# Evacuation of the 3x3 convolution's PSUM banks on ScalarE: two bands of the second group drained by one instruction

A Trainium2 kernel in raw Bass, reviewed for correctness before it was run.

## The reference

~~~python
import numpy as np
import jax
import jax.numpy as jnp
def _softmax(x, axis=-1):
    return jax.nn.softmax(x, axis=axis)
def _gelu(x):
    return jax.nn.gelu(x, approximate=True)
def _silu(x):
    return jax.nn.silu(x)
def _sigmoid(x):
    return jax.nn.sigmoid(x)
def _layernorm(x, axis=-1, eps=1e-5):
    m = jnp.mean(x, axis=axis, keepdims=True)
    v = jnp.var(x, axis=axis, keepdims=True)
    return (x - m) / jnp.sqrt(v + eps)
def _scatter_add(tgt, idx, src, axis=0):
    return tgt.at[idx].add(src)
def _segment_sum(src, seg, n):
    return jax.ops.segment_sum(src, seg, n)
kernel_name = 'mk_conv_preact_d1_conv_nchw512_a931c7'
def setup_inputs(seed: int = 0):
    np.random.seed(seed)
    _w = jnp.asarray
    def _rec_inputs():
        import jax
        import jax.numpy as jnp
        _gk = jax.random.key(seed)
        x = -7.109e-05 + 0.9999 * jax.random.normal(jax.random.fold_in(_gk, 1), (8, 512, 128, 128), jnp.float32)
        return x
    x = _rec_inputs()
    def _L0_conv_setup():
        import jax, jax.numpy as jnp
        import numpy as np
        GROUPS = 32
        C = 512
        CG = C // GROUPS
        B, H, W = (8, 128, 128)
        EPS = 1e-05
        def _gn(x, w, b):
            m = jnp.mean(x, axis=(2, 3), keepdims=True)
            v = jnp.mean((x - m) ** 2, axis=(2, 3), keepdims=True)
            xn = (x - m) * jax.lax.rsqrt(v + EPS)
            return xn * w[None, :, None, None] + b[None, :, None, None]
        def _conv1x1(x, w, b):
            return jnp.einsum('nchw,oc->nohw', x, w) + b[None, :, None, None]
        key = jax.random.key(seed)
        ks = jax.random.split(key, 12)
        s = lambda k, shape: jax.random.normal(k, shape, dtype=jnp.float32) * 0.05
        return {'x': jax.random.normal(ks[0], (B, C, H, W), dtype=jnp.float32), 'w_cc': s(ks[1], (CG, 2 * CG)), 'b_cc': s(ks[2], (CG,)), 'gn1_w': jnp.ones((CG,), jnp.float32), 'gn1_b': jnp.zeros((CG,), jnp.float32), 'w_s1': s(ks[3], (CG, CG)), 'b_s1': s(ks[4], (CG,)), 'w_ph': s(ks[5], (CG, CG)), 'b_ph': s(ks[6], (CG,)), 'w_pw': s(ks[7], (CG, CG)), 'b_pw': s(ks[8], (CG,)), 'w_s3': s(ks[9], (CG, CG, 3, 3)), 'b_s3': s(ks[10], (CG,)), 'gn2_w': jnp.ones((CG,), jnp.float32), 'gn2_b': jnp.zeros((CG,), jnp.float32)}
    _L0_conv_all = _L0_conv_setup()
    _L0_conv_in = {k: v for k, v in _L0_conv_all.items() if k in ('w_cc', 'b_cc', 'gn1_w', 'gn1_b', 'w_s1', 'b_s1', 'w_ph', 'b_ph', 'w_pw', 'b_pw', 'w_s3', 'b_s3', 'gn2_w', 'gn2_b', )}
    del _L0_conv_all
    return {
        "x": x,
        "L0_conv_w_cc": _L0_conv_in["w_cc"],
        "L0_conv_b_cc": _L0_conv_in["b_cc"],
        "L0_conv_gn1_w": _L0_conv_in["gn1_w"],
        "L0_conv_gn1_b": _L0_conv_in["gn1_b"],
        "L0_conv_w_s1": _L0_conv_in["w_s1"],
        "L0_conv_b_s1": _L0_conv_in["b_s1"],
        "L0_conv_w_ph": _L0_conv_in["w_ph"],
        "L0_conv_b_ph": _L0_conv_in["b_ph"],
        "L0_conv_w_pw": _L0_conv_in["w_pw"],
        "L0_conv_b_pw": _L0_conv_in["b_pw"],
        "L0_conv_w_s3": _L0_conv_in["w_s3"],
        "L0_conv_b_s3": _L0_conv_in["b_s3"],
        "L0_conv_gn2_w": _L0_conv_in["gn2_w"],
        "L0_conv_gn2_b": _L0_conv_in["gn2_b"],
    }
def reference(x, L0_conv_w_cc, L0_conv_b_cc, L0_conv_gn1_w, L0_conv_gn1_b, L0_conv_w_s1, L0_conv_b_s1, L0_conv_w_ph, L0_conv_b_ph, L0_conv_w_pw, L0_conv_b_pw, L0_conv_w_s3, L0_conv_b_s3, L0_conv_gn2_w, L0_conv_gn2_b):
    import jax
    import jax.numpy as jnp
    def _L0_conv_ref(x, w_cc, b_cc, gn1_w, gn1_b, w_s1, b_s1, w_ph, b_ph, w_pw, b_pw, w_s3, b_s3, gn2_w, gn2_b):
        import jax, jax.numpy as jnp
        import numpy as np
        GROUPS = 32
        C = 512
        CG = C // GROUPS
        B, H, W = (8, 128, 128)
        EPS = 1e-05
        def _gn(x, w, b):
            m = jnp.mean(x, axis=(2, 3), keepdims=True)
            v = jnp.mean((x - m) ** 2, axis=(2, 3), keepdims=True)
            xn = (x - m) * jax.lax.rsqrt(v + EPS)
            return xn * w[None, :, None, None] + b[None, :, None, None]
        def _conv1x1(x, w, b):
            return jnp.einsum('nchw,oc->nohw', x, w) + b[None, :, None, None]
        b, c, h, w = x.shape
        gx = x.reshape(b * GROUPS, c // GROUPS, h, w)
        gap = jnp.mean(gx, axis=(2, 3), keepdims=True)
        gmp = jnp.max(gx, axis=(2, 3), keepdims=True)
        ch = _conv1x1(jnp.concatenate([gap, gmp], axis=1), w_cc, b_cc)
        channel_weight = jax.nn.sigmoid(_gn(ch, gn1_w, gn1_b))
        x_h = jnp.mean(gx, axis=3, keepdims=True)
        x_w = jnp.mean(gx, axis=2, keepdims=True).transpose(0, 1, 3, 2)
        hw = _conv1x1(jnp.concatenate([x_h, x_w], axis=2), w_s1, b_s1)
        xh, xw = (hw[:, :, :h], hw[:, :, h:])
        pos_h = jax.nn.sigmoid(_conv1x1(xh, w_ph, b_ph))
        pos_w = jax.nn.sigmoid(_conv1x1(xw.transpose(0, 1, 3, 2), w_pw, b_pw))
        sx = gx * pos_h * pos_w
        sx = jax.lax.conv_general_dilated(sx, w_s3, (1, 1), 'SAME', dimension_numbers=('NCHW', 'OIHW', 'NCHW')) + b_s3[None, :, None, None]
        spatial_weight = jax.nn.sigmoid(_gn(sx, gn2_w, gn2_b))
        out = gx * (channel_weight * spatial_weight)
        return out.reshape(b, c, h, w)
    def _gn(v, G=32, eps=1e-5):
        B_, C_, H_, W_ = v.shape
        g = v.reshape(B_, G, C_ // G, H_, W_)
        m = jnp.mean(g, axis=(2, 3, 4), keepdims=True)
        s = jnp.var(g, axis=(2, 3, 4), keepdims=True)
        return ((g - m) / jnp.sqrt(s + eps)).reshape(v.shape)
    def _ln_c(v, eps=1e-6):
        m = jnp.mean(v, axis=1, keepdims=True)
        s = jnp.var(v, axis=1, keepdims=True)
        return (v - m) / jnp.sqrt(s + eps)
    def _ln_t(v, eps=1e-5):
        m = jnp.mean(v, axis=-1, keepdims=True)
        s = jnp.var(v, axis=-1, keepdims=True)
        return (v - m) / jnp.sqrt(s + eps)
    def _to_tokens(v):
        B_, C_, H_, W_ = v.shape
        return v.reshape(B_, C_, H_ * W_).transpose(0, 2, 1)
    def _from_tokens(t, like):
        B_, C_, H_, W_ = like.shape
        return t.transpose(0, 2, 1).reshape(B_, C_, H_, W_)
    x = x + _L0_conv_ref(_gn(x), L0_conv_w_cc, L0_conv_b_cc, L0_conv_gn1_w, L0_conv_gn1_b, L0_conv_w_s1, L0_conv_b_s1, L0_conv_w_ph, L0_conv_b_ph, L0_conv_w_pw, L0_conv_b_pw, L0_conv_w_s3, L0_conv_b_s3, L0_conv_gn2_w, L0_conv_gn2_b)
    return x
_drawn_inputs = setup_inputs
def setup_inputs(seed=0):
    import zlib
    import numpy as np
    out = dict(_drawn_inputs(seed))
    spreads = {'L0_conv_gn1_w': (1.0, 0.2),
     'L0_conv_gn1_b': (0.0, 0.8),
     'L0_conv_gn2_w': (1.0, 0.6),
     'L0_conv_gn2_b': (0.0, 0.8)}
    factors = {'L0_conv_w_s1': 22.983,
     'L0_conv_b_s1': 8.0,
     'L0_conv_w_ph': 8.0,
     'L0_conv_b_ph': 8.0,
     'L0_conv_w_pw': 8.0,
     'L0_conv_b_pw': 8.0,
     'L0_conv_b_s3': 64.0}
    for name, (base, spread) in spreads.items():
        noise = np.random.default_rng([zlib.crc32(name.encode()), seed]).standard_normal(out[name].shape)
        drawn = base * np.exp(spread * noise) if base else spread * noise
        out[name] = jnp.asarray(drawn.astype(out[name].dtype))
    for name, factor in factors.items():
        out[name] = (out[name] * factor).astype(out[name].dtype)
    return out
~~~

## The kernel before

This version passed the check below.

~~~python
from contextlib import ExitStack
import concourse.bass as bass
from concourse import mybir
F32 = mybir.dt.float32
BF16 = mybir.dt.bfloat16
ALU = mybir.AluOpType
ACT = mybir.ActivationFunctionType
AX_X = mybir.AxisListType.X
P = 128
N, C, HT, W = 8, 512, 128, 128
CG = 16
RB = P // CG
NB = HT // RB
GROUPS = N * C // CG
PIX = HT * W
WP = W + 2
UNITS = GROUPS // 2
XS = 6
EPS = 1e-5
KW = 3
BB = 4
BANKS = NB // BB
PAIRS = RB // 2
QUAD = 2 * CG
ROW_TILE = P // 2
W_LOADS = 3
LATE = BANKS + 1 + 2 * RB
def conv_attention(nc, x, by_channel, same_channel, row_masks, out):
    x_g = x.rearrange("n (g c) (b r) w -> (n g) r c b w", c=CG, r=RB)
    out_g = out.rearrange("n (g c) (b r) w -> (n g) r c b w", c=CG, r=RB)
    with ExitStack() as ctx:
        def sb(name, shape, dt=F32):
            return ctx.enter_context(nc.sbuf_tensor(name, shape, dt))
        def psum(name, shape):
            return ctx.enter_context(nc.psum_tensor(name, shape, F32))
        def sem(name):
            return ctx.enter_context(nc.semaphore(name))
        xt = sb("xt", [P, XS, 2, NB, W])
        gated = sb("gated", [P, 2, 2, NB + 2, WP])
        sp_buf = sb("sp_buf", [P, 4, NB, W])
        junk = sb("junk", [P, 3, NB * W], BF16)
        weights = sb("weights", [P, by_channel.shape[1]])
        masks = sb("masks", [P, 3, RB])
        mask_pix = sb("mask_pix", [P, RB])
        W_conv = sb("W_conv", [P, KW, P])
        w_part = sb("w_part", [P, 2, KW, P])
        W_s1h = sb("W_s1h", [P, P])
        W_s1w = sb("W_s1w", [P, P])
        W_rows = sb("W_rows", [P, P])
        W_cols = sb("W_cols", [P, P])
        b_pos = sb("b_pos", [P, 2])
        W_ph = sb("W_ph", [P, P])
        W_pw = sb("W_pw", [P, P])
        W_gap = sb("W_gap", [P, P])
        W_gmp = sb("W_gmp", [P, P])
        W_gap_m = sb("W_gap_m", [P, P])
        W_ch_m = sb("W_ch_m", [P, P])
        M_all = sb("M_all", [P, P])
        M_chan = sb("M_chan", [P, P])
        S_chan = sb("S_chan", [P, P])
        sums = sb("sums", [P, 2, 2, NB])
        fold8 = sb("fold8", [P, 2, 8, W])
        fold4 = sb("fold4", [P, 2, 4, W])
        fold2 = sb("fold2", [P, 2, 2, W])
        W_rows_m = sb("W_rows_m", [P, P])
        W_cols_m = sb("W_cols_m", [P, P])
        mx = sb("mx", [P, 2, 2])
        all_in = sb("all_in", [P, XS, 4])
        late_in = sb("late_in", [P, 2, LATE])
        early_in = sb("early_in", [P, 2, 1 + BANKS])
        gmx = sb("gmx", [P, 2, 2])
        negm = sb("negm", [P, XS, 2])
        var_e = sb("var_e", [P, 2, 4])
        rstd = sb("rstd", [P, XS, 4])
        gate_h = sb("gate_h", [P, 2, 2, NB])
        gate_hr = sb("gate_hr", [P, 2, 2, NB])
        gate_w = sb("gate_w", [P, 2, 2, W])
        ch = sb("ch", [P, 4, 2])
        cgate = sb("cgate", [P, 2, 2])
        kfac = sb("kfac", [P, XS, 2])
        consts = sb("consts", [P, 9])
        share2 = sb("share2", [P, 4, BANKS])
        negm2 = sb("negm2", [P, 4])
        var2_e = sb("var2_e", [P, 4])
        rstd2 = sb("rstd2", [P, 4])
        scale2 = sb("scale2", [P, 4])
        bias2 = sb("bias2", [P, 4])
        conv_ps = psum("conv_ps", [P, BANKS, BB, W])
        norm_ps = psum("norm_ps", [P, 512])
        pos_ps = psum("pos_ps", [P, 512])
        gn2_ps = psum("gn2_ps", [P, 512])
        cw_ps = psum("cw_ps", [P, 512])
        w_in = sem("w_in")
        w_dve = sem("w_dve")
        w_pe = sem("w_pe")
        w_pool = sem("w_pool")
        x_in = [[sem(f"x_in{s}{j}") for j in range(2)] for s in range(XS)]
        stored = [sem(f"stored{s}") for s in range(4)]
        sums_done = sem("sums_done")
        tot_done = sem("tot_done")
        mx_done = sem("mx_done")
        mxx_done = sem("mxx_done")
        all_mm = sem("all_mm")
        negm_done = sem("negm_done")
        sq_done = sem("sq_done")
        var_done = sem("var_done")
        rstd_done = sem("rstd_done")
        fold8_done = sem("fold8_done")
        fold4_done = sem("fold4_done")
        fold2_done = sem("fold2_done")
        pos_mm = sem("pos_mm")
        gates_done = sem("gates_done")
        ghr_done = sem("ghr_done")
        gp_done = sem("gp_done")
        mod_done = sem("mod_done")
        conv_mm = sem("conv_mm")
        evac = sem("evac")
        bank_free = sem("bank_free")
        upper_mm = sem("upper_mm")
        upper_ready = sem("upper_ready")
        late_mm = sem("late_mm")
        early_mm = sem("early_mm")
        negm2_done = sem("negm2_done")
        sq2_done = sem("sq2_done")
        var2_done = sem("var2_done")
        rstd2_done = sem("rstd2_done")
        aff2 = sem("aff2")
        sig2 = sem("sig2")
        fin_a = sem("fin_a")
        one_plus = sem("one_plus")
        final = sem("final")
        gmx_done = sem("gmx_done")
        ch_mm = sem("ch_mm")
        ch_in = sem("ch_in")
        ch_var = sem("ch_var")
        ch_norm = sem("ch_norm")
        cgate_done = sem("cgate_done")
        kfac_done = sem("kfac_done")
        def row_partitions(r):
            at = QUAD * (r // 2) + r % 2
            return slice(at, QUAD * (r // 2 + 1), 2)
        ROW_ORDER = [r + half for r in range(RB // 2) for half in (0, RB // 2)]
        def later(n, first):
            return not isinstance(n, int) or n >= first
        def real(u):
            return not isinstance(u, int) or 0 <= u < UNITS
        def turns(eng, body):
            for t in range(1 - XS, UNITS + 1):
                body(t, t % XS, t // XS)
        def loads(k, q, d):
            return 16 * RB * (k + (q + d) // XS + 1)
        ends = [0]
        for k in (2 * CG, KW * 3 * CG, CG, CG, CG, len(_VECS)):
            ends.append(ends[-1] + k)
        wcc_rep, wconv_rep, ws1_rep, wph_rep, wpw_rep, vec = [
            weights[:, i:e] for i, e in zip(ends[:-1], ends[1:])]
        wcc_rep = wcc_rep.rearrange("p (s o) -> p s o", s=2)
        wconv_rep = wconv_rep.rearrange("p (kw kh o) -> p kw kh o", kw=KW, kh=3)
        V = {n: vec[:, i:i + 1] for i, n in enumerate(_VECS)}
        LATE_MEAN2 = slice(0, BANKS)
        LATE_VAR2 = slice(BANKS, BANKS + 1)
        MAXIMA = slice(BANKS + 1, LATE)
        EARLY_VAR2 = slice(2, 3)
        EARLY_MEAN2 = slice(3, 3 + BANKS)
        def after_late(t):
            return t + 4
        block = ctx.enter_context(nc.Block())
        @block.sync
        def _(sp):
            sp.dma_start(weights[:, :], by_channel).then_inc(w_in, 16)
            sp.dma_start(S_chan[:, :], same_channel).then_inc(w_in, 16)
            sp.dma_start(masks[:], row_masks).then_inc(w_in, 16)
            def body(t, q, k):
                def group(rows, n):
                    size = CG * PIX
                    at = n * size if isinstance(n, int) else sp.snap(n * size)
                    first = rows[0, 0]
                    return [bass.AP(tensor=first.tensor, offset=at + r * W, ap=[list(d) for d in first.ap])
                            for r in range(RB)]
                def load(v, vs, j):
                    if real(v):
                        come = group(x_g, 2 * v + j)
                        if later(v, XS):
                            sp.wait_ge(final, 2 * (v - XS) + j + 1)
                        for r in ROW_ORDER:
                            sp.dma_start(xt[row_partitions(r), vs, j], come[r]).then_inc(x_in[vs][j], 16)
                def store(u, s, j):
                    if real(u):
                        g = 2 * (s % 2) + j
                        to = group(out_g, 2 * u + j)
                        sp.wait_ge(final, 2 * u + j + 1)
                        for r in ROW_ORDER:
                            sp.dma_start(to[r], sp_buf[row_partitions(r), g]).then_inc(stored[g], 16)
                store(t - 1, (q - 1) % XS, 0)
                store(t - 1, (q - 1) % XS, 1)
                load(t + XS - 1, (q + XS - 1) % XS, 1)
            turns(sp, body)
            for g in range(4):
                sp.wait_ge(stored[g], 16 * RB * (GROUPS // 4))
        @block.gpsimd
        def _(pool):
            nc.gpsimd.memset(M_all[:, :], 1.0 / (CG * PIX)).then_inc(w_pool, 1)
            nc.gpsimd.memset(consts[:, 0:4], -0.5).then_inc(w_pool, 1)
            nc.gpsimd.memset(consts[:, 4:8], EPS).then_inc(w_pool, 1)
            nc.gpsimd.memset(consts[:, 8:9], 1.0).then_inc(w_pool, 1)
            nc.gpsimd.memset(var_e[:], 1.0).then_inc(w_pool, 1)
            nc.gpsimd.memset(all_in[:], 0.0).then_inc(w_pool, 1)
            nc.gpsimd.memset(late_in[:], 0.0).then_inc(w_pool, 1)
            pool.wait_ge(w_pool, 7)
            pool.wait_ge(w_in, 16 * W_LOADS)
            def rstd2_power(u, s, j):
                g = 2 * (s % 2) + j
                n = 2 * u + j
                pool.wait_ge(var2_done, n + 1)
                if later(n, 4):
                    pool.wait_ge(aff2, 2 * (n - 3))
                nc.gpsimd.tensor_tensor(rstd2[:, g:g + 1], var2_e[:, g:g + 1], consts[:, 0:1],
                                        ALU.pow).then_inc(rstd2_done, 1)
            def scaled_row_gate(u, s):
                pool.wait_ge(gates_done, 4 * u + 4)
                if later(u, 2):
                    pool.wait_ge(gp_done, 2 * (u - 1))
                nc.gpsimd.tensor_tensor(gate_hr[:, s % 2], gate_h[:, s % 2],
                                        rstd[:, s, 0:2].unsqueeze(2).to_broadcast([P, 2, NB]),
                                        ALU.mult).then_inc(ghr_done, 1)
            def gate_products(u, s, j):
                d = s % 2
                if j == 0:
                    pool.wait_ge(ghr_done, u + 1)
                if later(u, 2):
                    pool.wait_ge(conv_mm, 8 * (u - 2) + 4 * (j + 1))
                nc.gpsimd.tensor_tensor(gated[:, d, j, 1:1 + NB, 1:1 + W],
                                        gate_w[:, d, j].unsqueeze(1).to_broadcast([P, NB, W]),
                                        gate_hr[:, d, j].unsqueeze(2).to_broadcast([P, NB, W]),
                                        ALU.mult).then_inc(gp_done, 1)
            def fold_columns(u):
                pool.wait_ge(fold4_done, u + 1)
                if later(u, 1):
                    pool.wait_ge(pos_mm, u)
                nc.gpsimd.tensor_tensor(fold2[:], fold4[:, :, 0:2], fold4[:, :, 2:4], ALU.add).then_inc(fold2_done, 1)
            def channel_variance(u, s):
                pool.wait_ge(ch_in, 2 * u + 2)
                if later(u, 1):
                    pool.wait_ge(ch_norm, u)
                nc.gpsimd.tensor_tensor(ch[:, 1], ch[:, 0], ch[:, 0], ALU.subtract).then_inc(ch_var, 1)
                pool.wait_ge(ch_var, 3 * u + 1)
                nc.gpsimd.tensor_tensor(ch[:, 2], ch[:, 1], ch[:, 1], ALU.mult).then_inc(ch_var, 1)
                pool.wait_ge(ch_var, 3 * u + 2)
                if later(u, 1):
                    pool.wait_ge(rstd_done, u)
                nc.gpsimd.tensor_tensor(var_e[:, (s + 1) % 2, 2:4], ch[:, 2], consts[:, 4:6],
                                        ALU.add).then_inc(ch_var, 1)
            def channel_norm(u, s):
                pool.wait_ge(rstd_done, u + 2)
                if later(u, 1):
                    pool.wait_ge(cgate_done, u)
                nc.gpsimd.tensor_tensor(ch[:, 3], ch[:, 1], rstd[:, (s + 1) % XS, 2:4], ALU.mult).then_inc(ch_norm, 1)
            def rstd_power(u, s):
                if real(u):
                    pool.wait_ge(var_done, u + 1)
                if real(u - 1):
                    pool.wait_ge(ch_var, 3 * (u - 1) + 3)
                if later(u, XS):
                    pool.wait_ge(final, 2 * (u - XS) + 2)
                first = 0 if real(u) else 2
                nc.gpsimd.tensor_tensor(rstd[:, s, first:4], var_e[:, s % 2, first:4], consts[:, first:4],
                                        ALU.pow).then_inc(rstd_done, 1)
            def end_factor(u, s):
                pool.wait_ge(cgate_done, u + 1)
                if later(u, XS):
                    pool.wait_ge(final, 2 * (u - XS) + 2)
                nc.gpsimd.tensor_tensor(kfac[:, s], cgate[:, s % 2], rstd[:, s, 0:2], ALU.mult).then_inc(kfac_done, 1)
            def body(t, q, k):
                a, sa = t + 1, (q + 1) % XS
                b, sb_ = t - 1, (q - 1) % XS
                c, sc = t + 2, (q + 2) % XS
                if real(t):
                    channel_norm(t, q)
                if real(a):
                    scaled_row_gate(a, sa)
                    gate_products(a, sa, 0)
                if real(t):
                    end_factor(t, q)
                if real(a):
                    gate_products(a, sa, 1)
                if real(c):
                    fold_columns(c)
                if real(b):
                    rstd2_power(b, sb_, 0)
                if real(a):
                    channel_variance(a, sa)
                if real(b):
                    rstd2_power(b, sb_, 1)
                if real(c) or real(a):
                    rstd_power(c, sc)
            turns(pool, body)
        @block.scalar
        def _(act):
            act.wait_ge(w_in, 16 * W_LOADS)
            act.wait_ge(w_pool, 7)
            def first_group(v):
                size = 2 * CG * PIX
                at = v * size if isinstance(v, int) else act.snap(v * size)
                first = x_g[0, 0]
                return [bass.AP(tensor=first.tensor, offset=at + r * W, ap=[list(d) for d in first.ap])
                        for r in range(RB)]
            def load(v, vs, come, rows):
                if real(v):
                    if rows[0] == 0 and later(v, XS):
                        act.wait_ge(final, 2 * (v - XS) + 1)
                    for r in rows:
                        act.dma_start(xt[row_partitions(r), vs, 0], come[r]).then_inc(x_in[vs][0], 16)
            def evacuate(u, s, n):
                j, k = n // BANKS, n % BANKS
                g = 2 * (s % 2) + j
                act.wait_ge(conv_mm, 8 * u + n + 1)
                if k == 0:
                    if later(u, 2):
                        act.wait_ge(stored[g], 8 * RB * (u - s % 2))
                sums2 = late_in[:, s % 2, k:k + 1] if j == 0 else early_in[:, s % 2, 1 + k:2 + k]
                nc.scalar.activation(sp_buf[:, g, k * BB:(k + 1) * BB], conv_ps[:, k], ACT.Identity,
                                     bias=V["b_s3"], accum_out=sums2).then_inc(evac, 1)
            def square2(u, s, j):
                g = 2 * (s % 2) + j
                n = 2 * u + j
                if j == 0:
                    act.wait_ge(late_mm, after_late(u))
                    sums2 = gn2_ps[:, LATE_MEAN2]
                else:
                    act.wait_ge(early_mm, u + 1)
                    sums2 = cw_ps[:, EARLY_MEAN2]
                if later(n, 4):
                    act.wait_ge(sig2, n - 3)
                nc.scalar.activation(share2[:, g], sums2, ACT.Copy, scale=-1.0,
                                     accum_out=negm2[:, g:g + 1]).then_inc(negm2_done, 1)
                act.wait_ge(negm2_done, n + 1)
                act.wait_ge(evac, BANKS * (n + 1))
                if later(n, 1):
                    act.wait_ge(sq2_done, n)
                squares = early_in[:, s % 2, 0:1] if j == 0 else late_in[:, (s + 1) % 2, BANKS:BANKS + 1]
                nc.scalar.activation(junk[:, 2], sp_buf[:, g].rearrange("p b w -> p (b w)"), ACT.Square,
                                     bias=negm2[:, g:g + 1], accum_out=squares).then_inc(sq2_done, 1)
            def variance2(u, s, j):
                g = 2 * (s % 2) + j
                n = 2 * u + j
                if j == 0:
                    act.wait_ge(early_mm, u + 1)
                    squares2 = cw_ps[:, EARLY_VAR2]
                else:
                    act.wait_ge(late_mm, after_late(u + 1))
                    squares2 = gn2_ps[:, LATE_VAR2]
                if later(n, 4):
                    act.wait_ge(rstd2_done, n - 3)
                nc.scalar.activation(var2_e[:, g:g + 1], squares2, ACT.Identity,
                                     bias=consts[:, 4:5]).then_inc(var2_done, 1)
            def spatial_gate(u, s, j):
                g = 2 * (s % 2) + j
                n = 2 * u + j
                act.wait_ge(rstd2_done, n + 1)
                if later(n, 4):
                    act.wait_ge(sig2, n - 3)
                nc.scalar.activation(scale2[:, g:g + 1], rstd2[:, g:g + 1], ACT.Copy,
                                     scale=V["gn2_w"]).then_inc(aff2, 1)
                act.wait_ge(aff2, 2 * n + 1)
                nc.scalar.activation(bias2[:, g:g + 1], negm2[:, g:g + 1], ACT.Identity,
                                     scale=scale2[:, g:g + 1], bias=V["gn2_b"]).then_inc(aff2, 1)
                act.wait_ge(aff2, 2 * n + 2)
                act.wait_ge(sq2_done, n + 1)
                flat = sp_buf[:, g].rearrange("p b w -> p (b w)")
                nc.scalar.activation(flat, flat, ACT.Sigmoid, scale=scale2[:, g:g + 1],
                                     bias=bias2[:, g:g + 1]).then_inc(sig2, 1)
            def gate_plus_one(u, s, j):
                flat = sp_buf[:, 2 * (s % 2) + j].rearrange("p b w -> p (b w)")
                act.wait_ge(sig2, 2 * u + j + 1)
                act.wait_ge(kfac_done, u + 1)
                nc.scalar.activation(flat, flat, ACT.Identity, scale=kfac[:, s, j:j + 1],
                                     bias=consts[:, 8:9]).then_inc(one_plus, 1)
            def square1(u, s, j, come):
                if j == 0:
                    act.wait_ge(negm_done, u + 1)
                act.wait_ge(x_in[s][j], come)
                if later(u, 1):
                    act.wait_ge(sq_done, 2 * u + j - 1)
                nc.scalar.activation(junk[:, j], xt[:, s, j].rearrange("p b w -> p (b w)"), ACT.Square,
                                     bias=negm[:, s, j:j + 1], accum_out=all_in[:, (s + 1) % XS, j:j + 1]).then_inc(sq_done, 1)
            def gates(u, s):
                d = s % 2
                pos = pos_ps[:, 0:2 * (NB + W)].rearrange("p (j n) -> p j n", j=2)
                act.wait_ge(pos_mm, u + 1)
                act.wait_ge(rstd_done, u + 1)
                for j in range(2):
                    nc.scalar.activation(gate_h[:, d, j], pos[:, j, 0:NB], ACT.Sigmoid,
                                         scale=rstd[:, s, j:j + 1], bias=b_pos[:, 0:1]).then_inc(gates_done, 1)
                if later(u, 2):
                    act.wait_ge(gp_done, 2 * (u - 1))
                for j in range(2):
                    nc.scalar.activation(gate_w[:, d, j], pos[:, j, NB:NB + W], ACT.Sigmoid,
                                         scale=rstd[:, s, j:j + 1], bias=b_pos[:, 1:2]).then_inc(gates_done, 1)
            def channel_in(u, s):
                act.wait_ge(ch_mm, u + 1)
                if later(u, 1):
                    act.wait_ge(ch_var, 3 * u)
                for j in range(2):
                    nc.scalar.activation(ch[:, 0, j:j + 1], cw_ps[:, j:j + 1], ACT.Identity,
                                         scale=rstd[:, s, j:j + 1], bias=V["b_cc"]).then_inc(ch_in, 1)
            def channel_gate(u, s):
                act.wait_ge(ch_norm, u + 1)
                if later(u, 2):
                    act.wait_ge(kfac_done, u - 1)
                nc.scalar.activation(cgate[:, s % 2], ch[:, 3], ACT.Sigmoid, scale=V["gn1_w"],
                                     bias=V["gn1_b"]).then_inc(cgate_done, 1)
            def body(t, q, k):
                a, sa = t + 1, (q + 1) % XS
                b, sb_ = t - 1, (q - 1) % XS
                c, sc = t + 2, (q + 2) % XS
                v, vs = t + XS - 2, (q + XS - 2) % XS
                come = first_group(v) if real(v) else None
                if real(a):
                    gates(a, sa)
                if real(b):
                    evacuate(b, sb_, 7)
                if real(t):
                    channel_gate(t, q)
                if real(c):
                    square1(c, sc, 0, loads(k, q, 2))
                load(v, vs, come, (0, 4))
                if real(t):
                    evacuate(t, q, 0)
                if real(c):
                    square1(c, sc, 1, loads(k, q, 2))
                load(v, vs, come, (1, 5))
                if real(t):
                    evacuate(t, q, 1)
                if real(b):
                    variance2(b, sb_, 0)
                    square2(b, sb_, 1)
                load(v, vs, come, (2, 6))
                if real(t):
                    evacuate(t, q, 2)
                if real(a):
                    channel_in(a, sa)
                if real(b):
                    spatial_gate(b, sb_, 0)
                load(v, vs, come, (3, 7))
                if real(t):
                    evacuate(t, q, 3)
                    evacuate(t, q, 4)
                if real(t):
                    evacuate(t, q, 5)
                if real(b):
                    variance2(b, sb_, 1)
                if real(t):
                    square2(t, q, 0)
                if real(b):
                    spatial_gate(b, sb_, 1)
                    gate_plus_one(b, sb_, 1)
                if real(t):
                    evacuate(t, q, 6)
            turns(act, body)
        @block.vector
        def _(dve):
            made = [0]
            def link(ins):
                made[0] += 1
                ins.then_inc(w_dve, 1)
                dve.wait_ge(w_dve, made[0])
            dve.wait_ge(w_in, 16 * W_LOADS)
            def expand(dst, rep, mask):
                by_row = mask.rearrange("p (q t) -> p q t", t=2)
                for pair in range(PAIRS):
                    link(nc.vector.tensor_tensor(
                        dst[:, QUAD * pair:QUAD * (pair + 1)].rearrange("p (o t) -> p o t", t=2),
                        rep.unsqueeze(2).to_broadcast([P, CG, 2]),
                        by_row[:, pair].unsqueeze(1).to_broadcast([P, CG, 2]), ALU.mult))
            for kw in range(KW):
                expand(W_conv[:, kw], wconv_rep[:, kw, 1], masks[:, 1])
                for i, kh in enumerate((0, 2)):
                    expand(w_part[:, i, kw], wconv_rep[:, kw, kh], masks[:, kh])
                    link(nc.vector.tensor_tensor(W_conv[:, kw], W_conv[:, kw], w_part[:, i, kw], ALU.add))
            expand(W_s1h[:, :], ws1_rep[:, :], masks[:, 1])
            expand(W_ph[:, :], wph_rep[:, :], masks[:, 1])
            expand(W_pw[:, :], wpw_rep[:, :], masks[:, 1])
            expand(W_gmp[:, :], wcc_rep[:, 1], masks[:, 1])
            for dst, rep in ((W_s1w, ws1_rep[:, :]), (W_gap, wcc_rep[:, 0])):
                for pair in range(PAIRS):
                    link(nc.vector.tensor_scalar(
                        dst[:, QUAD * pair:QUAD * (pair + 1)].rearrange("p (o t) -> p o t", t=2),
                        rep.unsqueeze(2).to_broadcast([P, CG, 2]), 1.0 / RB, None, ALU.mult))
            link(nc.vector.tensor_tensor(W_ch_m[:, :], W_gap[:, :], W_gmp[:, :], ALU.add))
            link(nc.vector.tensor_scalar(W_gap_m[:, :], W_gap[:, :], 1.0 / (NB * W), None, ALU.mult))
            link(nc.vector.tensor_scalar(M_chan[:, :], S_chan[:, :], 1.0 / PIX, None, ALU.mult))
            link(nc.vector.tensor_scalar(mask_pix[:, :], masks[:, 1], float(PIX), None, ALU.mult))
            dve.wait_ge(w_pe, 1)
            link(nc.vector.tensor_copy(W_rows_m[:, :], pos_ps[:, 0:P]))
            link(nc.vector.tensor_copy(W_cols_m[:, :], pos_ps[:, P:2 * P]))
            link(nc.vector.tensor_scalar(W_rows[:, :], pos_ps[:, 0:P], 1.0 / W, None, ALU.mult))
            link(nc.vector.tensor_scalar(W_cols[:, :], pos_ps[:, P:2 * P], 1.0 / NB, None, ALU.mult))
            link(nc.vector.tensor_tensor(W_gap_m[:, :], W_gap_m[:, :], norm_ps[:, 0:P], ALU.subtract))
            link(nc.vector.tensor_tensor(b_pos[:, :], pos_ps[:, 2 * P:2 * P + 2], vec[:, 4:6], ALU.add))
            link(nc.vector.memset(gated[:].rearrange("p s j b w -> p (s j b w)"), 0.0))
            def gate_x(u, s, j):
                g = 2 * (s % 2) + j
                n = 2 * u + j
                flat = sp_buf[:, g].rearrange("p b w -> p (b w)")
                dve.wait_ge(sig2, n + 1)
                if j == 1:
                    dve.wait_ge(one_plus, u + 1)
                nc.vector.scalar_tensor_tensor(flat, xt[:, s, j].rearrange("p b w -> p (b w)"), negm[:, s, j:j + 1],
                                               flat, ALU.add, ALU.mult).then_inc(fin_a, 1)
            def add_x(u, s, j):
                g = 2 * (s % 2) + j
                n = 2 * u + j
                flat = sp_buf[:, g].rearrange("p b w -> p (b w)")
                dve.wait_ge(fin_a, n + 1)
                dve.wait_ge(kfac_done, u + 1)
                nc.vector.scalar_tensor_tensor(flat, flat, kfac[:, s, j:j + 1],
                                               xt[:, s, j].rearrange("p b w -> p (b w)"),
                                               ALU.mult, ALU.add).then_inc(final, 1)
            def add_mean(u, s, j):
                g = 2 * (s % 2) + j
                flat = sp_buf[:, g].rearrange("p b w -> p (b w)")
                dve.wait_ge(fin_a, 2 * u + j + 1)
                nc.vector.tensor_scalar(flat, flat, negm[:, s, j:j + 1], None, ALU.subtract).then_inc(final, 1)
            def fold_columns(u, s):
                if later(u, 1):
                    dve.wait_ge(fold4_done, u)
                nc.vector.tensor_tensor(fold8[:], xt[:, s, :, 0:8], xt[:, s, :, 8:16], ALU.add).then_inc(fold8_done, 1)
                dve.wait_ge(fold8_done, u + 1)
                if later(u, 1):
                    dve.wait_ge(fold2_done, u)
                nc.vector.tensor_tensor(fold4[:], fold8[:, :, 0:4], fold8[:, :, 4:8], ALU.add).then_inc(fold4_done, 1)
            def row_sums(u, s, come):
                for j in range(2):
                    dve.wait_ge(x_in[s][j], come)
                if later(u, 2):
                    dve.wait_ge(pos_mm, u - 1)
                nc.vector.tensor_reduce(sums[:, s % 2].rearrange("p j b -> p (j b)"),
                                        xt[:, s].rearrange("p j b w -> p (j b) w"), AX_X,
                                        ALU.add).then_inc(sums_done, 1)
            def totals(u, s):
                dve.wait_ge(sums_done, u + 1)
                if later(u, XS):
                    dve.wait_ge(ch_mm, u - XS + 1)
                nc.vector.tensor_reduce(all_in[:, s, 2:4], sums[:, s % 2], AX_X, ALU.add).then_inc(tot_done, 1)
            def maxima(u, s):
                if later(u, 1):
                    dve.wait_ge(mxx_done, u)
                nc.vector.tensor_reduce(mx[:, s % 2], xt[:, s].rearrange("p j b w -> p j (b w)"), AX_X,
                                        ALU.max).then_inc(mx_done, 1)
                dve.wait_ge(mx_done, u + 1)
                if later(u, 2):
                    dve.wait_ge(late_mm, after_late(u - 5))
                nc.vector.tensor_tensor(late_in[:, (s + 1) % 2, MAXIMA].rearrange("p (j r) -> p j r", j=2),
                                        mx[:, s % 2].unsqueeze(2).to_broadcast([P, 2, RB]),
                                        mask_pix[:, :].unsqueeze(1).to_broadcast([P, 2, RB]),
                                        ALU.mult).then_inc(mxx_done, 1)
            def channel_maxima(u, s):
                dve.wait_ge(late_mm, after_late(u - 3))
                if real(u - 4):
                    dve.wait_ge(var2_done, 2 * (u - 4) + 2)
                if real(u - 3):
                    dve.wait_ge(negm2_done, 2 * (u - 3) + 1)
                if later(u, 2):
                    dve.wait_ge(ch_mm, u - 1)
                nc.vector.tensor_reduce(gmx[:, s % 2], gn2_ps[:, MAXIMA].rearrange("p (j r) -> p j r", j=2),
                                        AX_X, ALU.max).then_inc(gmx_done, 1)
            def variance1(u, s):
                dve.wait_ge(all_mm, u + 2)
                if later(u, 2):
                    dve.wait_ge(rstd_done, u - 1)
                nc.vector.tensor_scalar(var_e[:, s % 2, 0:2], norm_ps[:, 0:2], EPS, None, ALU.add).then_inc(var_done, 1)
            def mean1(u, s):
                dve.wait_ge(all_mm, u + 1)
                if later(u, XS):
                    dve.wait_ge(final, 2 * (u - XS) + 2)
                nc.vector.tensor_scalar(negm[:, s], norm_ps[:, 2:4], -1.0, None, ALU.mult).then_inc(negm_done, 1)
            def modulate(u, s, j):
                dve.wait_ge(gp_done, 2 * u + j + 1)
                inner = gated[:, s % 2, j, 1:1 + NB, 1:1 + W]
                nc.vector.scalar_tensor_tensor(inner, xt[:, s, j], negm[:, s, j:j + 1], inner,
                                               ALU.add, ALU.mult).then_inc(mod_done, 1)
            def body(t, q, k):
                a, sa = t + 1, (q + 1) % XS
                b, sb_ = t - 1, (q - 1) % XS
                c, sc = t + 2, (q + 2) % XS
                e, se = t + 3, (q + 3) % XS
                if real(e):
                    row_sums(e, se, loads(k, q, 3))
                    totals(e, se)
                if real(c):
                    channel_maxima(c, sc)
                if real(e):
                    maxima(e, se)
                if real(a):
                    modulate(a, sa, 0)
                    modulate(a, sa, 1)
                if real(b):
                    gate_x(b, sb_, 0)
                    add_x(b, sb_, 0)
                if real(c):
                    variance1(c, sc)
                if real(e):
                    mean1(e, se)
                    fold_columns(e, se)
                if real(b):
                    gate_x(b, sb_, 1)
                    add_mean(b, sb_, 1)
            turns(dve, body)
        @block.tensor
        def _(pe):
            pe.wait_ge(w_dve, 70)
            pe.wait_ge(w_pool, 7)
            nc.tensor.matmul(norm_ps[:, 0:P], M_all[:, :], W_ch_m[:, :], start=True, stop=True)
            nc.tensor.matmul(pos_ps[:, 0:P], W_s1h[:, :], W_ph[:, :], start=True, stop=True)
            nc.tensor.matmul(pos_ps[:, P:2 * P], W_s1w[:, :], W_pw[:, :], start=True, stop=True)
            nc.tensor.matmul(pos_ps[:, 2 * P:2 * P + 1], W_ph[:, :], V["b_s1"], start=True, stop=True)
            nc.tensor.matmul(pos_ps[:, 2 * P + 1:2 * P + 2], W_pw[:, :], V["b_s1"], start=True,
                             stop=True).then_inc(w_pe, 1)
            pe.wait_ge(w_dve, 77)
            pos = pos_ps[:, 0:2 * (NB + W)].rearrange("p (j n) -> p j n", j=2)
            def mm(ps, lhsT, rhs, start=True, stop=True):
                return nc.tensor.matmul(ps, lhsT, rhs, start=start, stop=stop)
            def body(t, q, k):
                a, sa = t + 1, (q + 1) % XS
                b, sb_ = t - 1, (q - 1) % XS
                c, sc = t + 2, (q + 2) % XS
                dc = sc % 2
                e, se = t + 3, (q + 3) % XS
                def all_channels():
                    if real(c) or real(e):
                        if real(e):
                            pe.wait_ge(tot_done, e + 1)
                        if real(c):
                            pe.wait_ge(sq_done, 2 * c + 2)
                            pe.wait_ge(negm_done, c + 1)
                            if later(c, 1):
                                pe.wait_ge(var_done, c)
                        mm(norm_ps[:, 0:4], M_all[:, :], all_in[:, se]).then_inc(all_mm, 1)
                def late():
                    if real(t):
                        pe.wait_ge(evac, 8 * t + BANKS)
                    if real(b):
                        pe.wait_ge(sq2_done, 2 * b + 2)
                        pe.wait_ge(negm2_done, 2 * b + 2)
                    if real(b - 1):
                        pe.wait_ge(var2_done, 2 * b)
                    if real(e):
                        pe.wait_ge(mxx_done, e + 1)
                    if real(c):
                        pe.wait_ge(gmx_done, c + 1)
                    if real(t) or real(b) or real(e):
                        mm(gn2_ps[:, 0:LATE], M_chan[:, :], late_in[:, q % 2]).then_inc(late_mm, 1)
                def early():
                    if real(b):
                        pe.wait_ge(sq2_done, 2 * b + 1)
                        pe.wait_ge(evac, 8 * b + 8)
                        if later(b, 1):
                            pe.wait_ge(var2_done, 2 * b - 1)
                            pe.wait_ge(negm2_done, 2 * b)
                        mm(cw_ps[:, 2:3 + BANKS], M_chan[:, :], early_in[:, sb_ % 2]).then_inc(early_mm, 1)
                def positions():
                    if real(c):
                        pe.wait_ge(sums_done, c + 1)
                        pe.wait_ge(fold2_done, c + 1)
                        pe.wait_ge(negm_done, c + 1)
                        if later(c, 1):
                            pe.wait_ge(gates_done, 4 * c)
                        shift = negm[:, sc].unsqueeze(2)
                        mm(pos[:, :, 0:NB], W_rows[:, :], sums[:, dc], stop=False)
                        mm(pos[:, :, 0:NB], W_rows_m[:, :], shift.to_broadcast([P, 2, NB]), start=False)
                        for i in range(2):
                            mm(pos[:, :, NB:NB + W], W_cols[:, :], fold2[:, :, i], start=i == 0, stop=False)
                        mm(pos[:, :, NB:NB + W], W_cols_m[:, :], shift.to_broadcast([P, 2, W]),
                           start=False).then_inc(pos_mm, 1)
                def channel():
                    if real(a):
                        pe.wait_ge(gmx_done, a + 1)
                        pe.wait_ge(tot_done, a + 1)
                        if later(a, 1):
                            pe.wait_ge(ch_in, 2 * (a - 1) + 2)
                        if real(b - 1):
                            pe.wait_ge(negm2_done, 2 * b)
                        mm(cw_ps[:, 0:2], W_gap_m[:, :], all_in[:, sa, 2:4], stop=False)
                        mm(cw_ps[:, 0:2], W_gmp[:, :], gmx[:, sa % 2], start=False).then_inc(ch_mm, 1)
                def tiles(u, d, n, half, kw, start):
                    j, k = n // BANKS, n % BANKS
                    for o in range(PAIRS):
                        band = 1 + BB * k
                        if half == 1 and o == 0:
                            band -= 1
                        if half == 0 and o == PAIRS - 1:
                            band += 1
                        rows = slice(ROW_TILE * half, ROW_TILE * (half + 1))
                        cols = slice(QUAD * o, QUAD * (o + 1))
                        ins = mm(conv_ps[cols, k], W_conv[rows, kw, cols],
                                 gated[rows, d, j, band:band + BB, kw:kw + W], start=start and kw == 0,
                                 stop=not start and kw == KW - 1)
                    return ins
                def slot(n, first=0, last=KW):
                    if real(t) and first == 0:
                        if n % BANKS == 0:
                            pe.wait_ge(mod_done, 2 * t + n // BANKS + 1)
                        if later(8 * t + n, BANKS):
                            pe.wait_ge(evac, 8 * t + n - BANKS + 1)
                        pe.sem_inc(bank_free, 1)
                    for kw in range(first, last):
                        if real(t):
                            ins = tiles(t, q % 2, n, 0, kw, True)
                            if kw == KW - 1:
                                ins.then_inc(upper_mm, 1)
                        if real(t) if n > 0 else real(b):
                            if kw == 0:
                                pe.wait_ge(upper_mm, 8 * t + n)
                                pe.sem_inc(upper_ready, 1)
                            if n > 0:
                                ins = tiles(t, q % 2, n - 1, 1, kw, False)
                            else:
                                ins = tiles(b, sb_ % 2, 7, 1, kw, False)
                            if kw == KW - 1:
                                ins.then_inc(conv_mm, 1)
                slot(0)
                slot(1)
                slot(2)
                channel()
                early()
                for n in range(3, 7):
                    slot(n)
                late()
                all_channels()
                positions()
                slot(7)
            turns(pe, body)
_VECS = ["b_cc", "gn1_w", "gn1_b", "b_s1", "b_ph", "b_pw", "b_s3", "gn2_w", "gn2_b"]
def kernel(**inputs):
    import numpy as np
    import concourse.bacc as bacc
    from concourse.bass_utils import run_bass_kernel_spmd
    def get(name):
        return np.asarray(inputs["L0_conv_" + name])
    p = np.arange(P)
    c, r = p % QUAD // 2, 2 * (p // QUAD) + p % 2
    o = np.arange(RB)
    same_channel = (c[:, None] == c[None, :]).astype(np.float32)
    row_masks = np.stack([o[None, :] == (r[:, None] + 1 - kh) % RB for kh in range(3)], 1).astype(np.float32)
    wconv = get("w_s3").transpose(1, 3, 2, 0).reshape(CG, KW * 3 * CG)
    arrays = {
        "x": np.asarray(inputs["x"]),
        "by_channel": np.concatenate([get("w_cc").reshape(CG, 2, CG).transpose(2, 1, 0).reshape(CG, 2 * CG),
                                      wconv, get("w_s1"), get("w_ph").T, get("w_pw").T,
                                      np.stack([get(n) for n in _VECS], 1)], 1)[c],
        "same_channel": same_channel,
        "row_masks": row_masks.reshape(P, 3 * RB),
    }
    arrays = {f"in_{n}": np.ascontiguousarray(a) for n, a in arrays.items()}
    nc = bacc.Bacc("TRN2", target_bir_lowering=False, num_devices=1)
    t = {n[3:]: nc.dram_tensor(n, a.shape, mybir.dt.from_np(a.dtype), kind="ExternalInput").ap()
         for n, a in arrays.items()}
    out = nc.dram_tensor("out_0", (N, C, HT, W), F32, kind="ExternalOutput").ap()
    conv_attention(nc, t["x"], t["by_channel"], t["same_channel"], t["row_masks"], out)
    res = run_bass_kernel_spmd(nc, [arrays], core_ids=[0])
    return res.results[0]["out_0"]
~~~

## The change

The convolution result of each group leaves PSUM in four ScalarE activations of one bank each, which add `b_s3` and produce partial sums for the second normalisation. The change drains the first two banks of the second group (n = 4 and 5) with one activation over both banks, saving one fixed instruction cost per unit. It waits for the later of the two convolutions, raises `evac` by 2 so that all other thresholds stay valid, and lets one `accum_out` hold the sum of both banks.

~~~diff
--- before.py
+++ after.py
@@ -319,8 +319,18 @@
                         act.wait_ge(stored[g], 8 * RB * (u - s % 2))
                 sums2 = late_in[:, s % 2, k:k + 1] if j == 0 else early_in[:, s % 2, 1 + k:2 + k]
                 nc.scalar.activation(sp_buf[:, g, k * BB:(k + 1) * BB], conv_ps[:, k], ACT.Identity,
                                      bias=V["b_s3"], accum_out=sums2).then_inc(evac, 1)
+            def evacuate_pair(u, s, n):
+                j, k = n // BANKS, n % BANKS
+                g = 2 * (s % 2) + j
+                act.wait_ge(conv_mm, 8 * u + n + 2)
+                if k == 0:
+                    if later(u, 2):
+                        act.wait_ge(stored[g], 8 * RB * (u - s % 2))
+                sums2 = late_in[:, s % 2, k:k + 1] if j == 0 else early_in[:, s % 2, 1 + k:2 + k]
+                nc.scalar.activation(sp_buf[:, g, k * BB:(k + 2) * BB], conv_ps[:, k:k + 2], ACT.Identity,
+                                     bias=V["b_s3"], accum_out=sums2).then_inc(evac, 2)
             def square2(u, s, j):
                 g = 2 * (s % 2) + j
                 n = 2 * u + j
                 if j == 0:
@@ -443,11 +453,9 @@
                     spatial_gate(b, sb_, 0)
                 load(v, vs, come, (3, 7))
                 if real(t):
                     evacuate(t, q, 3)
-                    evacuate(t, q, 4)
-                if real(t):
-                    evacuate(t, q, 5)
+                    evacuate_pair(t, q, 4)
                 if real(b):
                     variance2(b, sb_, 1)
                 if real(t):
                     square2(t, q, 0)
~~~

## The check

The check is the build for the chip, then a run in the instruction-level simulator with its race detector on. The run must end, and the outputs must be finite and agree with the reference within bounds. The ways it can end:

A. it passes
B. a data race: two accesses to the same memory (SBUF, PSUM or DRAM) that nothing orders, a PSUM bank conflict among them
C. a semaphore race: a wait that different increments can meet, or an increment or clear that is not ordered with a wait and can change what the wait sees
D. deadlock or hang: instructions wait on each other for ever, whether the build finds the cycle, the simulator stops, or the run times out
E. NaN or inf turns up in an output or on the way
F. wrong values: finite, but they differ from the reference by more than the check allows
G. a read of memory that was never written or still holds another tile's data, or an access out of bounds
H. the build refuses the kernel: no space, an operand or instruction that the hardware rules do not allow, or a check of the builder such as low-precision accumulation
I. the chip stops the program with an error

## The review, before the run

**Partial sums in `early_in` (least trust).** This tensor is `[P, 2, 1 + BANKS]`, five columns per parity.
- Column 0 is written by `square2` for j = 0. Columns 1 to 4 were written by `evacuate` for n = 4..7 through `early_in[:, s % 2, 1 + k:2 + k]`.
- In `evacuate_pair(t, q, 4)`, j = 1 and k = 0, so `accum_out` is column 1 only. n = 6 and 7 still write columns 3 and 4. No instruction writes column 2 any more, in either parity.
- GpSimd clears `all_in` and `late_in`, but there is no memset of `early_in`. The old code did not need one.
- The reader still takes every column: `mm(cw_ps[:, 2:3 + BANKS], M_chan[:, :], early_in[:, sb_ % 2])`.

At turn t = 1 (b = 0), `early()` multiplies `M_chan` with column 2, which holds the NaN fill. `cw_ps` column 4 becomes NaN on every partition. `EARLY_MEAN2` is `slice(3, 7)`, so `square2(0, ., 1)` reads column 4 and folds it into `negm2` with `accum_out`. From there NaN enters the squares, `var2_e`, `rstd2`, `bias2`, the sigmoid and group 1 of unit 0. Every odd group follows. Had column 2 been zero, the arithmetic would be right, because only the sum of the four columns is used.

**`evac` counts.** Per unit: four singles, one +2, then n = 6 and 7, which is still 8. `square2(t, q, 0)` and `late()` need 8t+4, reached before the pair. `early()` needs 8b+8, reached after `evacuate(b, 7)`. Safe.

**Deadlock.** The pair waits for `conv_mm` 8t+6, raised when slot(6) finishes the lower half of n = 5. Slots 4, 5 and 6 need `evac` 8t+1, 8t+2 and 8t+3, all from earlier single evacuations. Slot(7) needs 8t+4. The first wait that needs the pair is slot(0) of the next turn, at 8t+5. `channel()` and `early()` before slot(3) depend on ScalarE work that precedes the pair. No cycle.

**PSUM banks.** The pair reads banks 0 and 1 after both halves of n = 4 and n = 5 are complete. PE may meanwhile write banks 2 and 3 in slot(7). Bank 0 is rewritten after 8t+5 and bank 1 after 8t+6; both need the pair's completion. The Trainium skill's advanced details allow one instruction to read several PSUM banks on trn2. No collision.

**`sp_buf` reuse.** The `stored[g]` wait is kept for k = 0 and covers all eight rows. `square2` for j = 1 runs on the same engine after `evac` 8u+8. Safe.

**`early_in` reuse.** Column 1 is written later than before. The previous matmul of that parity was ordered by `early_mm` waits in the preceding turn. No new race.

**Builder.** The input is `[P, 2, 4, 128]` and the output `[P, 8, 128]`, both 1024 elements per partition, contiguous and in the same order. Elsewhere the code gives activations equal shapes, so a strict shape check would refuse this one; the DMA into `masks` already tolerates a different view. An increment of 2 on a compute instruction is new here: the skill's overview says compute semaphores step by 1. Both are lesser risks.

**Numerics.** One fp32 accumulation over 1024 values instead of two over 512 is harmless.

The unwritten column decides the outcome. It is a never-written read, but SBUF filled with NaN shows it as a non-finite value in the `early()` matmul and then in the output. Clearing `early_in` at start-up, with the `w_pool` count raised to 8, would repair it.

A 4%, B 2%, C 2%, D 1%, E 49%, F 2%, G 26%, H 13%, I 1%

Forecast: E.

## The result

The version read memory that it had not written, or went out of bounds.

~~~text
RuntimeError: Attempt to read data for sbuf tensor early_in (id: 38) accessed memory that's partially uninitialized
~~~

## The repair

A later version passed the same check. Against the failing version:

~~~diff
--- before.py
+++ after.py
@@ -206,7 +206,8 @@
             nc.gpsimd.memset(var_e[:], 1.0).then_inc(w_pool, 1)
             nc.gpsimd.memset(all_in[:], 0.0).then_inc(w_pool, 1)
             nc.gpsimd.memset(late_in[:], 0.0).then_inc(w_pool, 1)
-            pool.wait_ge(w_pool, 7)
+            nc.gpsimd.memset(early_in[:], 0.0).then_inc(w_pool, 1)
+            pool.wait_ge(w_pool, 8)
             pool.wait_ge(w_in, 16 * W_LOADS)
             def rstd2_power(u, s, j):
                 g = 2 * (s % 2) + j
@@ -297,7 +298,7 @@
         @block.scalar
         def _(act):
             act.wait_ge(w_in, 16 * W_LOADS)
-            act.wait_ge(w_pool, 7)
+            act.wait_ge(w_pool, 8)
             def first_group(v):
                 size = 2 * CG * PIX
                 at = v * size if isinstance(v, int) else act.snap(v * size)
@@ -617,7 +618,7 @@
         @block.tensor
         def _(pe):
             pe.wait_ge(w_dve, 70)
-            pe.wait_ge(w_pool, 7)
+            pe.wait_ge(w_pool, 8)
             nc.tensor.matmul(norm_ps[:, 0:P], M_all[:, :], W_ch_m[:, :], start=True, stop=True)
             nc.tensor.matmul(pos_ps[:, 0:P], W_s1h[:, :], W_ph[:, :], start=True, stop=True)
             nc.tensor.matmul(pos_ps[:, P:2 * P], W_s1w[:, :], W_pw[:, :], start=True, stop=True)
~~~

## Which parts matter

Each of these was run through the same check:

- only the part of the repair at lines 209 to 209 (from `pool.wait_ge(w_pool, 7)`) of the failing version: passed the check
- only the part of the repair at lines 300 to 300 (from `act.wait_ge(w_pool, 7)`) of the failing version: deadlocked ("DeadlockException: Deadlock detected! / simulate(): machine quiescent with 18 timeline(s) still parked — deadlock: /   core 0 I-104: parked on SemWait { wait: SyncWait { sync_type: semaphore, id: 152, ant_name: Some("final"), wait_mode: sem_ge_imm, wait_value: Some(1), wait_reg: None }, receive_overhead_ns: 0 }")
- only the part of the repair at lines 620 to 620 (from `pe.wait_ge(w_pool, 7)`) of the failing version: deadlocked ("DeadlockException: Deadlock detected! / simulate(): machine quiescent with 37 timeline(s) still parked — deadlock: /   core 0 I-104: parked on SemWait { wait: SyncWait { sync_type: semaphore, id: 152, ant_name: Some("final"), wait_mode: sem_ge_imm, wait_value: Some(1), wait_reg: None }, receive_overhead_ns: 0 }")

## Why

**The fault.** `early_in` has the shape `[P, 2, 1 + BANKS]`, which is five columns per parity. Before the change every column had a writer. `square2` for j = 0 wrote column 0, and `evacuate` for n = 4, 5, 6 and 7 wrote columns 1, 2, 3 and 4 through `early_in[:, s % 2, 1 + k:2 + k]`.

The change replaces the calls for n = 4 and 5 with `evacuate_pair(t, q, 4)`. There k = 0, so its one `accum_out` fills column 1 with the sum of both banks. Columns 3 and 4 keep their writers, and column 2 has none in either parity. The failing version clears `all_in` and `late_in` on GpSimd, but not `early_in`.

The only reader still takes all five columns: `mm(cw_ps[:, 2:3 + BANKS], M_chan[:, :], early_in[:, sb_ % 2])`. It runs first in turn t = 1, where b = 0, after `pe.wait_ge(sq2_done, 2 * b + 1)` and `pe.wait_ge(evac, 8 * b + 8)`. By then columns 0, 1, 3 and 4 of parity 0 are written and column 2 is not. This fits "partially uninitialized" in the message. The message names the tensor; the column and the turn come from the code.

**What the repair does.** The first hunk adds `nc.gpsimd.memset(early_in[:], 0.0).then_inc(w_pool, 1)` and raises GpSimd's own wait to 8. Alone, it passed the check, so it is sufficient.

It is a cure and does not merely silence the check. Column 2 stays 0 for the whole run, because nothing else writes it. The matmul therefore puts 0 in column 4 of `cw_ps`. `square2` for j = 1 only sums the four columns of `EARLY_MEAN2`, so (sum of banks 0 and 1) + 0 + bank 2 + bank 3 equals the old total.

The memset is also ordered before the later writes and reads without the other two hunks. The first write of `early_in`, by `evacuate_pair(0, 0, 4)`, needs `conv_mm`. That needs `mod_done`, which needs `gp_done`. GpSimd raises `gp_done` only after `pool.wait_ge(w_pool, 8)`. The matmul comes later still, behind `evac` and `sq2_done`.

**The other two hunks.** Raising `act.wait_ge(w_pool, 7)` or `pe.wait_ge(w_pool, 7)` to 8 does not touch the fault. Each, applied alone, deadlocked by a missing increment, not by a cycle. The seven memsets that raise `w_pool` stand in the GpSimd block, ahead of the ScalarE and TensorE blocks, and no later line raises it, so a wait for 8 never ends.

With the ScalarE wait stuck, `sig2` never rises, so VectorE never raises `final`. With the TensorE wait stuck, `w_pe` never rises, and VectorE stops in its set-up at `dve.wait_ge(w_pe, 1)`. In the ScalarE case the parked wait on `final` for 1 must be SyncE's first store, since ScalarE's own load wait for that value lies behind its stuck opening wait. With the memset present these two lines are harmless, but the run of the first hunk shows they are not needed.

**Not settled.** The memset without GpSimd's wait raised to 8 was not run. Reading fewer columns, or placing the pair's sum so that the columns stay contiguous, was not run. Why 18 timelines are parked in one deadlock and 37 in the other is not shown.

## On a chip

It could do harm on a chip, and nothing in the code would catch it: `cw_ps` column 4 would be computed from whatever bytes lay in column 2 of `early_in`, and `square2` would add that to the mean of the second group of every unit. Zero bytes would leave the result right; any other values enter the mean as their per-channel sum divided by `PIX`. This rests on the code; nothing shown says what SBUF holds at the start, and there was no run on a chip.

## The review in hindsight

The review found the cause exactly: "No instruction writes column 2 any more, in either parity". It named the right reader, the right turn (t = 1, b = 0) and the repair that later passed. The decisive step was listing a writer for each of the five columns and setting that against the slice the matmul reads.

It then chose another letter, E at 49% against G at 26%. The step that went wrong is "SBUF filled with NaN shows it as a non-finite value in the `early()` matmul and then in the output". It assumed that the simulator performs the read and that the fault appears only as NaN further on. The run stopped at the read itself. The review had already written "It is a never-written read", and that read comes before any arithmetic on the value, so the earliest event in its own chain was case G.

The worries about unequal view shapes and an increment of 2 did not come true: the repaired version keeps both and passes. The checks of `evac` counts, PSUM banks and deadlock held.

## What to carry to other kernels

When several instructions that each write one column of a statistics tensor are merged, list every column the reader still takes and name its writer. A column that lost its writer must be given, ordered before the read, a value that leaves the reader's result unchanged (0 for the sum here), or be left out of the read. This simulator stopped at the read of the unwritten column, before any NaN was reported downstream. When a wait threshold is raised past the total that the code's increments reach, the matching increment must come with it: raised alone, the wait deadlocked in both runs here.
